# A change to a kernel

A Trainium2 kernel in Tile for eight cores. Each change is traced through the code before it is run; then its result is given, and at the end why.

## The inputs

From the reference program:

~~~python
kernel_name = 'mk_decoder_preln_d1_seqx_r8_6ad89b'
~~~

The reference program's inputs, by name, type and shape, before any split over the cores:

~~~text
x: bfloat16 [16, 128, 256]
ctx_2048: bfloat16 [16, 128, 256]
L0_attn_q_a_w: bfloat16 [256, 192]
L0_attn_q_a_ln_w: bfloat16 [192]
L0_attn_q_b_w: bfloat16 [192, 6144]
L0_attn_kv_a_w: bfloat16 [256, 128]
L0_attn_kv_a_ln_w: bfloat16 [64]
L0_attn_kv_b_w: bfloat16 [64, 8192]
L0_attn_o_w: bfloat16 [4096, 256]
L0_xattn_time_decay: bfloat16 [256]
L0_xattn_time_first: bfloat16 [256]
L0_ffn_Wr: bfloat16 [256, 8]
L0_ffn_Wg: bfloat16 [8, 256, 176]
L0_ffn_Wu: bfloat16 [8, 256, 176]
L0_ffn_Wd: bfloat16 [8, 176, 256]
L0_ffn_Sg: bfloat16 [256, 704]
L0_ffn_Su: bfloat16 [256, 704]
L0_ffn_Sd: bfloat16 [704, 256]
L0_ffn_Wsg: bfloat16 [256, 1]
~~~

## The kernel

This version passes the check below.

~~~python
import numpy as np
import ml_dtypes
from concourse import mybir
import concourse.bass as bass
F32 = mybir.dt.float32
BF16 = mybir.dt.bfloat16
ACT = mybir.ActivationFunctionType
ALU = mybir.AluOpType
AX = mybir.AxisListType
GROUPS = [list(range(8))]
NEG = -1.0e30
A8 = ("core_a", "core_b", "hbm")
def input_shard_spec():
    return {
        "x": (A8, None, None),
        "ctx_2048": (A8, None, None),
        "L0_attn_q_b_w": (None, A8),
        "L0_attn_kv_b_w": (None, A8),
        "L0_attn_o_w": (A8, None),
    }
def _tables():
    t = np.arange(128, dtype=np.float64)
    inv = 1.0 / 10000.0 ** (np.arange(0, 64, 2, dtype=np.float64) / 64)
    ang = t[:, None] * inv[None, :]
    cos, sin = np.cos(ang), np.sin(ang)
    f32 = np.concatenate([np.eye(128), cos, cos, -sin, sin], axis=1).astype(np.float32)
    bf = np.concatenate([np.eye(128), np.tile(cos.T, (4, 1)), np.tile(sin.T, (4, 1))], axis=1)
    sel = np.zeros((9, 17 * 128))
    for f in range(1408):
        sel[f // 176, f] = 0.5
    sel[8, 1408:2112] = 0.5
    return f32, bf.astype(ml_dtypes.bfloat16), sel.astype(ml_dtypes.bfloat16)
def kernel(tc, ins, outs):
    nc = tc.nc
    out = outs[0]
    g = lambda n: ins["L0_" + n][tuple(slice(None) for _ in ins["L0_" + n].shape)]
    tabf_np, tabb_np, sel_np = _tables()
    tabf_d = nc.inline_tensor(tabf_np, name="tabf")
    tabb_d = nc.inline_tensor(tabb_np, name="tabb")
    sel_d = nc.inline_tensor(sel_np, name="seltab")
    with (
        tc.sbuf_pool(name="w", bufs=1) as W,
        tc.sbuf_pool(name="s2", bufs=2) as S2,
        tc.sbuf_pool(name="s3", bufs=3) as S3,
        tc.sbuf_pool(name="s4", bufs=4) as S4,
        tc.psum_pool(name="psc", bufs=4) as PSC,
        tc.psum_pool(name="ppt", bufs=1) as PPT,
        tc.psum_pool(name="ppo", bufs=1) as PPO,
        tc.psum_pool(name="pmm", bufs=2) as PMM,
    ):
        def mmt(shape, dt=F32):
            return PMM.tile(shape, dt, tag="mm", name="mm")
        def sct(shape, dt=F32):
            return PSC.tile(shape, dt, tag="sc", name="sc")
        qb = W.tile([96, 2, 768], BF16, name="qb")
        kvb = W.tile([64, 4, 256], BF16, name="kvb")
        ow = W.tile([128, 4, 256], BF16, name="ow")
        tabb = W.tile([128, 384], BF16, name="tabb")
        tabf = W.tile([128, 256], F32, name="tabf")
        xs = W.tile([128, 2, 256], BF16, name="xs")
        wa = W.tile([128, 2, 320], BF16, name="wa")
        nc.sync.dma_start(out=qb[:], in_=g("attn_q_b_w").rearrange("(k p) n -> p k n", p=96))
        nc.scalar.dma_start(out=tabb[:], in_=tabb_d[:, :])
        nc.scalar.dma_start(out=kvb[:], in_=g("attn_kv_b_w").rearrange("r (h n) -> r h n", h=4))
        nc.sync.dma_start(out=xs[:], in_=ins["x"][:, :, :].rearrange("b t c -> t b c"))
        nc.scalar.dma_start(out=ow[:], in_=g("attn_o_w").rearrange("(h p) n -> p h n", p=128))
        nc.sync.dma_start(out=wa[:, :, 0:192], in_=g("attn_q_a_w").rearrange("(p k) n -> p k n", k=2))
        nc.scalar.dma_start(out=wa[:, :, 192:320], in_=g("attn_kv_a_w").rearrange("(p k) n -> p k n", k=2))
        nc.gpsimd.dma_start(out=tabf[:], in_=tabf_d[:, :])
        qln = W.tile([96, 2], BF16, name="qln")
        nc.sync.dma_start(out=qln[:], in_=g("attn_q_a_ln_w").rearrange("(k p) -> p k", p=96), allow_slow_non_contiguous=True)
        kln = W.tile([128, 64], BF16, name="kln")
        nc.scalar.dma_start(out=kln[:], in_=g("attn_kv_a_ln_w").unsqueeze(0).to_broadcast([128, 64]))
        cx = W.tile([128, 2, 256], BF16, name="cx")
        nc.sync.dma_start(out=cx[:], in_=ins["ctx_2048"][:, :, :].rearrange("b t c -> t b c"))
        tdb = W.tile([128, 2, 2], BF16, name="tdb")
        nc.scalar.dma_start(out=tdb[:, 0, :], in_=g("xattn_time_decay").rearrange("(p k) -> p k", k=2))
        nc.scalar.dma_start(out=tdb[:, 1, :], in_=g("xattn_time_first").rearrange("(p k) -> p k", k=2))
        wr = W.tile([128, 2, 9], BF16, name="wr")
        nc.sync.dma_start(out=wr[:, :, 0:8], in_=g("ffn_Wr").rearrange("(p k) n -> p k n", k=2), allow_slow_non_contiguous=True)
        nc.sync.dma_start(out=wr[:, :, 8:9], in_=g("ffn_Wsg").rearrange("(p k) n -> p k n", k=2), allow_slow_non_contiguous=True)
        sel = W.tile([128, 17, 128], BF16, name="sel")
        nc.gpsimd.memset(sel[:], 0.0)
        nc.scalar.dma_start(out=sel[0:9], in_=sel_d[:, :].rearrange("e (j f) -> e j f", j=17))
        wg = W.tile([128, 2, 2176], BF16, name="wg")
        wu = W.tile([128, 2, 2176], BF16, name="wu")
        wd = W.tile([128, 17, 256], BF16, name="wd")
        nc.gpsimd.memset(wg[:, :, 2112:2176], 0.0)
        nc.gpsimd.memset(wu[:, :, 2112:2176], 0.0)
        nc.gpsimd.memset(wd[64:128, 16, :], 0.0)
        def load_ffn(after):
            ds = []
            for (dst, rt, sh) in ((wg, "ffn_Wg", "ffn_Sg"), (wu, "ffn_Wu", "ffn_Su")):
                for k in range(2):
                    ds.append(nc.sync.dma_start(
                        out=dst[:, k, 0:1408].rearrange("p (e f) -> p e f", e=8),
                        in_=g(rt).rearrange("e (p k) f -> k p e f", k=2)[k],
                    ))
                ds.append(nc.sync.dma_start(out=dst[:, :, 1408:2112], in_=g(sh).rearrange("(p k) f -> p k f", k=2)))
            ds.append(nc.sync.dma_start(out=wd[:, 0:11, :], in_=g("ffn_Wd").rearrange("e f n -> (e f) n").rearrange("(j p) n -> p j n", p=128)))
            ds.append(nc.sync.dma_start(out=wd[:, 11:16, :], in_=g("ffn_Sd")[0:640, :].rearrange("(j p) n -> p j n", p=128)))
            ds.append(nc.sync.dma_start(out=wd[0:64, 16, :], in_=g("ffn_Sd")[640:704, :]))
            for d in ds:
                tc.add_manual_dep(d.ins, after.ins.name, mybir.DependencyInfo(mybir.DependencyClass.Sync, mybir.DependencyReason.DATA), reason="weights after the exchange")
        identb = tabb[:, 0:128]
        cosT = tabb[:, 128:256]
        sinT = tabb[:, 256:384]
        identf = tabf[:, 0:128]
        cosK = tabf[:, 128:192]
        sinK = tabf[:, 192:256]
        mineR = W.tile([96, 2, 4, 64], BF16, name="mineR")
        mineL = W.tile([96, 2, 4, 64], BF16, name="mineL")
        mineV = W.tile([128, 2, 256], BF16, name="mineV")
        allR = W.tile([96, 8, 2, 4, 64], BF16, name="allR")
        allL = W.tile([96, 8, 2, 4, 64], BF16, name="allL")
        allV = W.tile([128, 8, 2, 256], BF16, name="allV")
        qT = W.tile([128, 4, 2, 96], BF16, name="qT")
        kvT = W.tile([128, 2, 4, 64], BF16, name="kvT")
        qb4 = qb[:].rearrange("p k (h n) -> p k h n", h=4)
        nc.vector.tensor_copy(mineR[:], qb4[:, :, :, 128:192])
        ps = sct([128, 4, 2, 96], BF16)
        for h in range(4):
            for k in range(2):
                nc.tensor.transpose(ps[:, h, k, :], qb[:, k, h * 192:h * 192 + 128], identb[0:96, 0:96])
        nc.vector.tensor_copy(qT[:], ps[:])
        ps = sct([128, 2, 4, 64], BF16)
        for h in range(4):
            for v in range(2):
                nc.tensor.transpose(ps[:, v, h, :], kvb[:, h, v * 128:v * 128 + 128], identb[0:64, 0:64])
        nc.vector.tensor_copy(kvT[:], ps[:])
        pw = mmt([96, 2, 4, 64])
        for h in range(4):
            for k in range(2):
                nc.tensor.matmul(pw[:, k, h, :], lhsT=qT[:, h, k, :], rhs=kvT[:, 0, h, :], start=True, stop=True)
        nc.vector.tensor_copy(mineL[:], pw[:])
        pv = mmt([128, 2, 256])
        for h in range(4):
            r0 = 64 * (h % 2)
            nc.tensor.matmul(pv[r0:r0 + 64, h // 2, :], lhsT=kvT[:, 1, h, :], rhs=ow[:, h, :], start=True, stop=True)
        load_ffn(nc.scalar.copy(mineV[:], pv[:]))
        fl = lambda t, p: t.rearrange(p)
        with tc.collective(replica_groups=GROUPS, shared_outs=[allR[:], allL[:], allV[:]], sems=3) as cc:
            sems = cc.sems
            incs = []
            for (dst, src, p, sem) in ((allR, mineR, "k h n", sems[0]), (allL, mineL, "k h n", sems[1]), (allV, mineV, "k n", sems[2])):
                incs.append(cc.remote_dma_broadcast_einops(
                    dst[:].rearrange("p r %s -> p r (%s)" % (p, p)), src[:].rearrange("p %s -> p (%s)" % (p, p)),
                    remote_sem=sem, repeat="R p f -> S p R f"))
            for (dst, sem, inc) in zip((allR, allL, allV), sems, incs):
                cc.wait_inc(sem, inc, acquire=[dst[:]])
        tdf = W.tile([128, 2, 2], F32, name="tdf")
        nc.vector.tensor_copy(tdf[:], tdb[:])
        wrf = W.tile([128, 2, 9], F32, name="wrf")
        nc.vector.tensor_copy(wrf[:], wr[:])
        wdec = W.tile([128, 2], F32, name="wdec")
        nc.scalar.activation(wdec[:], tdf[:, 0, :], ACT.Exp)
        nc.vector.tensor_scalar(out=wdec[:], in0=wdec[:], scalar1=-1.0, scalar2=None, op0=ALU.mult)
        qlnf = W.tile([96, 2], F32, name="qlnf")
        nc.vector.tensor_scalar(out=qlnf[:], in0=qln[:], scalar1=192.0 ** -0.5, scalar2=None, op0=ALU.mult)
        mhalf = W.tile([128, 4], F32, name="mhalf")
        nc.gpsimd.memset(mhalf[:], -0.5)
        def rsq(dst, src, eps, n):
            tmp = S2.tile([128, 4], F32, name="rsqtmp")
            nc.vector.tensor_scalar(out=tmp[:, 0:n], in0=src, scalar1=eps, scalar2=None, op0=ALU.add)
            nc.gpsimd.tensor_tensor(out=dst, in0=tmp[:, 0:n], in1=mhalf[:, 0:n], op=ALU.pow)
        def layernorm(src, dst, nm):
            st = S2.tile([128, 6], F32, name="st_" + nm)
            nc.vector.bn_stats(out=st[:], in_=src)
            mv = S2.tile([128, 2], F32, name="mv_" + nm)
            nc.vector.bn_aggr(out=mv[:], in_=st[:])
            rs = S2.tile([128, 1], F32, name="rs_" + nm)
            rsq(rs[:], mv[:, 1:2], 1e-5, 1)
            nc.vector.tensor_scalar(out=dst, in0=src, scalar1=mv[:, 0:1], scalar2=rs[:], op0=ALU.subtract, op1=ALU.mult)
        qaT = W.tile([96, 2, 2, 128], BF16, name="qaT")
        CK = W.tile([128, 2, 65], BF16, name="CK")
        KT = W.tile([128, 2, 3, 128], BF16, name="KT")
        vT = W.tile([128, 2, 2, 128], F32, name="vT")
        nc.gpsimd.memset(CK[:, :, 64:65], 1.0)
        st = W.tile([128, 2, 6], F32, name="stA")
        mv = W.tile([128, 2, 2], F32, name="mvA")
        rs = W.tile([128, 2], F32, name="rsA")
        xn = W.tile([128, 2, 256], BF16, name="xnA")
        for b in range(2):
            nc.vector.bn_stats(out=st[:, b, :], in_=xs[:, b, :])
            nc.vector.bn_aggr(out=mv[:, b, :], in_=st[:, b, :])
        rsq(rs[:], mv[:, :, 1], 1e-5, 2)
        pt = sct([128, 2, 2, 128], BF16)
        for b in range(2):
            nc.vector.tensor_scalar(out=xn[:, b, :], in0=xs[:, b, :], scalar1=mv[:, b, 0:1], scalar2=rs[:, b:b + 1], op0=ALU.subtract, op1=ALU.mult)
            for k in range(2):
                nc.tensor.transpose(pt[:, b, k, :], xn[:, b, k::2], identb)
        xnT = W.tile([128, 2, 2, 128], BF16, name="xnT")
        nc.vector.tensor_copy(xnT[:], pt[:])
        ss = W.tile([128, 2, 2], F32, name="ssA")
        sc = W.tile([128, 2, 2], F32, name="sclA")
        pqs = []
        for b in range(2):
            pq = PSC.tile([128, 320], F32, tag="sc", name="sc")
            pqs.append(pq)
            for k in range(2):
                nc.tensor.matmul(pq[:], lhsT=xnT[:, b, k, :], rhs=wa[:, k, :], start=(k == 0), stop=(k == 1))
            junk = S2.tile([128, 192], BF16, name="junk")
            nc.scalar.activation(junk[:], pq[:, 0:192], ACT.Square, scale=192.0 ** -0.5, accum_out=ss[:, b, 0:1])
            nc.scalar.activation(junk[:, 0:64], pq[:, 192:256], ACT.Square, scale=0.125, accum_out=ss[:, b, 1:2])
        rsq(sc[:].rearrange("p b a -> p (b a)"), ss[:].rearrange("p b a -> p (b a)"), 1e-6, 4)
        qa = W.tile([128, 2, 192], BF16, name="qaA")
        ptq = sct([96, 2, 2, 128], BF16)
        for b in range(2):
            nc.scalar.activation(qa[:, b, :], pqs[b][:, 0:192], ACT.Copy, scale=sc[:, b, 0:1])
            for k in range(2):
                nc.tensor.transpose(ptq[:, k, b, :], qa[:, b, 96 * k:96 * k + 96], identb)
        for k in range(2):
            nc.scalar.activation(qaT[:, k, :, :], ptq[:, k, :, :], ACT.Copy, scale=qlnf[:, k:k + 1])
        kd = W.tile([128, 2, 3, 2, 64], BF16, name="kdA")
        for b in range(2):
            pq = pqs[b]
            nc.vector.scalar_tensor_tensor(out=kd[:, b, 0, 0, :], in0=pq[:, 192:256], scalar=sc[:, b, 1:2], in1=kln[:], op0=ALU.mult, op1=ALU.mult)
            r1 = S2.tile([128, 64], F32, name="r1")
            r2 = S2.tile([128, 64], F32, name="r2")
            nc.vector.tensor_tensor(out=r1[:], in0=pq[:, 256:320], in1=cosK, op=ALU.mult)
            nc.vector.tensor_tensor(out=r2[:, 0:32], in0=pq[:, 288:320], in1=sinK[:, 0:32], op=ALU.mult)
            nc.vector.tensor_tensor(out=r2[:, 32:64], in0=pq[:, 256:288], in1=sinK[:, 32:64], op=ALU.mult)
            nc.vector.tensor_tensor(out=kd[:, b, 1, 0, :], in0=r1[:], in1=r2[:], op=ALU.add)
            nc.vector.tensor_copy(kd[:, b, 2, 0, 0:32], kd[:, b, 1, 0, 32:64])
            nc.vector.tensor_scalar(out=kd[:, b, 2, 0, 32:64], in0=kd[:, b, 1, 0, 0:32], scalar1=-1.0, scalar2=None, op0=ALU.mult)
            nc.gpsimd.tensor_copy(CK[:, b, 0:64], kd[:, b, 0, 0, :])
            nc.gpsimd.tensor_copy(kd[:, b, :, 1, :], kd[:, b, :, 0, :])
            pt = PPT.tile([128, 3, 128], BF16, tag="pt", name="pt")
            for j in range(3):
                nc.tensor.transpose(pt[:, j, :], kd[:, b, j, :, :].rearrange("p a d -> p (a d)"), identb)
            nc.vector.tensor_copy(KT[:, b, :, :], pt[:])
        pt = sct([128, 2, 2, 128], BF16)
        for b in range(2):
            for k in range(2):
                nc.tensor.transpose(pt[:, b, k, :], cx[:, b, k::2], identb)
        nc.scalar.copy(vT[:], pt[:])
        Qlat = W.tile([128, 16, 256], BF16, name="Qlat")
        Qc = W.tile([128, 16, 256], BF16, name="Qc")
        Qs = W.tile([128, 16, 256], BF16, name="Qs")
        RC = W.tile([128, 2, 32], F32, name="RC")
        def proj(dst, src, R):
            for hp in range(2):
                for k in range(2):
                    nc.tensor.matmul(
                        dst[:, hp], lhsT=src[:, R, k, 2 * hp:2 * hp + 2, :].rearrange("p h n -> p (h n)"), rhs=qaT[:, k, :, :],
                        start=(k == 0), stop=(k == 1))
        def qrope(R):
            pX = sct([128, 2, 2, 128])
            proj(pX, allR, R)
            for (dst, tab) in ((Qc, cosT), (Qs, sinT)):
                nc.vector.tensor_tensor(
                    out=dst[:, 2 * R:2 * R + 2, :].rearrange("p a (b t) -> p (a b) t", b=2), in0=pX[:].rearrange("p a b t -> p (a b) t"),
                    in1=tab.unsqueeze(1).to_broadcast([128, 4, 128]), op=ALU.mult)
        def qlat(R):
            pL = mmt([128, 2, 256])
            proj(pL, allL, R)
            nc.scalar.copy(Qlat[:, 2 * R:2 * R + 2, :], pL[:])
        oT = W.tile([128, 2, 16, 128], BF16, name="oT")
        PTs, ons = {}, {}
        def scores(b, gi):
            sps = [sct([128, 4, 128]) for _ in range(2)]
            for j, Qx in enumerate((Qlat, Qc, Qs)):
                for par in range(2):
                    r0 = 64 * par
                    nc.tensor.matmul(sps[par][:], lhsT=KT[r0:r0 + 64, b, j, :], rhs=Qx[r0:r0 + 64, 4 * gi:4 * gi + 4, b * 128:b * 128 + 128],
                                     start=(j == 0), stop=(j == 2))
            for par in range(2):
                PT = S4.tile([128, 4, 128], BF16, name="PT")
                nc.scalar.activation(PT[:], sps[par][:], ACT.Exp)
                nc.gpsimd.affine_select(out=PT[:], in_=PT[:], pattern=[[0, 4], [1, 128]], base=0, channel_multiplier=-1, compare_op=ALU.is_ge, fill=0.0)
                PTs[b, gi, par] = PT
        def pv_(b, gi):
            on = S3.tile([128, 4, 2, 64], BF16, name="on")
            ons[b, gi] = on
            for par in range(2):
                PT = PTs[b, gi, par]
                po = mmt([128, 4, 65])
                for i in range(4):
                    nc.tensor.matmul(po[:, i, :], lhsT=PT[:, i, :], rhs=CK[:, b, :], start=True, stop=True)
                rc = RC[:, b, gi * 8 + par * 4:gi * 8 + par * 4 + 4]
                nc.vector.reciprocal(rc, po[:, :, 64])
                nc.vector.tensor_tensor(out=on[:, :, par, :], in0=po[:, :, 0:64], in1=rc.unsqueeze(2).to_broadcast([128, 4, 64]), op=ALU.mult)
        def otr(b, gi):
            on = ons[b, gi]
            pt = PPT.tile([128, 4, 128], BF16, tag="pt", name="pt")
            for i in range(4):
                nc.tensor.transpose(pt[:, i, :], on[:, i, :, :].rearrange("p a d -> p (a d)"), identb)
            nc.vector.tensor_copy(oT[:, b, 4 * gi:4 * gi + 4, :], pt[:])
        xn2T = W.tile([128, 2, 2, 128], BF16, name="xn2T")
        x2 = W.tile([128, 2, 256], F32, name="x2")
        CT = W.tile([128, 2, 128], BF16, name="CT")
        C9s = [W.tile([128, 128], BF16, name="C9_%d" % b) for b in range(2)]
        for b in range(2):
            nc.gpsimd.memset(C9s[b][:], 0.0)
        def post(b):
            def bnk(shape, dt=F32):
                if b == 0:
                    return PPO.tile(shape, dt, tag="po", name="po")
                return PPT.tile(shape, dt, tag="pt", name="pt")
            pp = bnk([128, 256])
            for pr in range(16):
                nc.tensor.matmul(pp[:], lhsT=oT[:, b, pr, :], rhs=allV[:, pr // 2, pr % 2, :], start=(pr == 0), stop=(pr == 15))
            x1 = S2.tile([128, 256], F32, name="x1")
            nc.vector.tensor_tensor(out=x1[:], in0=pp[:], in1=xs[:, b, :], op=ALU.add)
            kn = S2.tile([128, 256], F32, name="kn")
            layernorm(x1[:], kn[:], "x")
            pk = bnk([128, 2, 128])
            for k in range(2):
                nc.tensor.transpose(pk[:, k, :], kn[:, k::2], identf)
            kT = S2.tile([128, 2, 128], F32, name="kT")
            nc.scalar.copy(kT[:], pk[:])
            PP = S2.tile([128, 2, 129], F32, name="PP")
            AA = S2.tile([128, 2, 129], F32, name="AA")
            BB = S2.tile([128, 2, 129], F32, name="BB")
            nc.gpsimd.memset(PP[:, :, 0:1], -1e38)
            nc.gpsimd.memset(AA[:, :, 0:1], 0.0)
            nc.gpsimd.memset(BB[:, :, 0:1], 0.0)
            for k in range(2):
                nc.vector.tensor_tensor_scan(out=PP[:, k, 1:129], data0=wdec[:, k:k + 1].to_broadcast([128, 128]), data1=kT[:, k, :], initial=-1e38, op0=ALU.add, op1=ALU.max)
            D = S2.tile([128, 4, 2, 128], F32, name="D")
            Q = S2.tile([128, 2, 128], F32, name="Q")
            prev, cur = PP[:, :, 0:128], PP[:, :, 1:129]
            for k in range(2):
                nc.vector.scalar_tensor_tensor(out=D[:, 0, k, :], in0=PP[:, k, 0:128], scalar=wdec[:, k:k + 1], in1=PP[:, k, 1:129], op0=ALU.add, op1=ALU.subtract)
            nc.vector.tensor_tensor(out=D[:, 1], in0=kT[:], in1=cur, op=ALU.subtract)
            E = S2.tile([128, 4, 2, 128], F32, name="E")
            nc.scalar.activation(E[:, 0:2], D[:, 0:2], ACT.Exp)
            for k in range(2):
                nc.vector.scalar_tensor_tensor(out=Q[:, k, :], in0=kT[:, k, :], scalar=tdf[:, 1, k:k + 1], in1=PP[:, k, 0:128], op0=ALU.add, op1=ALU.max)
            nc.vector.tensor_tensor(out=D[:, 2], in0=prev, in1=Q[:], op=ALU.subtract)
            for k in range(2):
                nc.vector.scalar_tensor_tensor(out=D[:, 3, k, :], in0=kT[:, k, :], scalar=tdf[:, 1, k:k + 1], in1=Q[:, k, :], op0=ALU.add, op1=ALU.subtract)
            nc.scalar.activation(E[:, 2:4], D[:, 2:4], ACT.Exp)
            AV = S2.tile([128, 2, 128], F32, name="AV")
            nc.vector.tensor_tensor(out=AV[:], in0=E[:, 1], in1=vT[:, b], op=ALU.mult)
            for k in range(2):
                nc.vector.tensor_tensor_scan(out=AA[:, k, 1:129], data0=E[:, 0, k, :], data1=AV[:, k, :], initial=0.0, op0=ALU.mult, op1=ALU.add)
                nc.vector.tensor_tensor_scan(out=BB[:, k, 1:129], data0=E[:, 0, k, :], data1=E[:, 1, k, :], initial=0.0, op0=ALU.mult, op1=ALU.add)
            n1 = S2.tile([128, 2, 128], F32, name="n1")
            n2 = S2.tile([128, 2, 128], F32, name="n2")
            d1 = S2.tile([128, 2, 128], F32, name="d1")
            nc.gpsimd.tensor_tensor(out=n2[:], in0=E[:, 3], in1=vT[:, b], op=ALU.mult)
            nc.vector.tensor_tensor(out=n1[:], in0=E[:, 2], in1=AA[:, :, 0:128], op=ALU.mult)
            nc.vector.tensor_tensor(out=n1[:], in0=n1[:], in1=n2[:], op=ALU.add)
            nc.vector.tensor_tensor(out=d1[:], in0=E[:, 2], in1=BB[:, :, 0:128], op=ALU.mult)
            nc.vector.tensor_tensor(out=d1[:], in0=d1[:], in1=E[:, 3], op=ALU.add)
            y = S2.tile([128, 2, 128], F32, name="y")
            nc.vector.reciprocal(d1[:], d1[:])
            nc.vector.tensor_tensor(out=y[:], in0=n1[:], in1=d1[:], op=ALU.mult)
            py = bnk([128, 128, 2])
            for k in range(2):
                nc.tensor.transpose(py[:, :, k], y[:, k, :], identf)
            nc.vector.tensor_tensor(out=x2[:, b, :], in0=py[:].rearrange("p c k -> p (c k)"), in1=x1[:], op=ALU.add)
            xn2 = S2.tile([128, 256], F32, name="xn2")
            layernorm(x2[:, b, :], xn2[:], "f")
            pt = bnk([128, 2, 128])
            for k in range(2):
                nc.tensor.transpose(pt[:, k, :], xn2[:, k::2], identf)
            xf = S2.tile([128, 2, 128], F32, name="xf")
            nc.vector.tensor_copy(xf[:], pt[:])
            nc.scalar.copy(xn2T[:, :, b, :], pt[:])
            pr_ = bnk([128, 9])
            for k in range(2):
                nc.tensor.matmul(pr_[:], lhsT=xf[:, k, :], rhs=wrf[:, k, :], start=(k == 0), stop=(k == 1))
            lg = S2.tile([128, 9], F32, name="lg")
            nc.vector.tensor_copy(lg[:], pr_[:])
            m8 = S2.tile([128, 8], F32, name="m8")
            nc.vector.max(out=m8[:], in_=lg[:, 0:8])
            nmx = S2.tile([128, 1], F32, name="nmx")
            nc.vector.tensor_scalar(out=nmx[:], in0=m8[:, 0:1], scalar1=-1.0, scalar2=None, op0=ALU.mult)
            ex = S2.tile([128, 9], F32, name="ex")
            sm = S2.tile([128, 2], F32, name="sm")
            nc.scalar.activation(ex[:, 0:8], lg[:, 0:8], ACT.Exp, bias=nmx[:], accum_out=sm[:, 0:1])
            nc.scalar.activation(sm[:, 1:2], lg[:, 8:9], ACT.Exp, scale=-1.0)
            nc.vector.tensor_scalar(out=sm[:, 1:2], in0=sm[:, 1:2], scalar1=1.0, scalar2=None, op0=ALU.add)
            rcp = S2.tile([128, 2], F32, name="rcp")
            nc.vector.reciprocal(rcp[:], sm[:])
            C9 = C9s[b]
            msk = S2.tile([128, 8], F32, name="msk")
            nc.vector.tensor_scalar(out=msk[:], in0=lg[:, 0:8], scalar1=m8[:, 1:2], scalar2=rcp[:, 0:1], op0=ALU.is_ge, op1=ALU.mult)
            nc.vector.tensor_tensor(out=C9[:, 0:8], in0=ex[:, 0:8], in1=msk[:], op=ALU.mult)
            nc.vector.tensor_copy(C9[:, 8:9], rcp[:, 1:2])
            pt = bnk([128, 128], BF16)
            nc.tensor.transpose(pt[:], C9[:], identb)
            nc.scalar.copy(CT[:, b, :], pt[:])
        hT = W.tile([128, 17, 2, 128], BF16, name="hT")
        fin = W.tile([128, 2, 256], BF16, name="fin")
        allO = W.tile([128, 8, 2, 256], BF16, name="allO")
        def ffn(b):
            pd = mmt([128, 256])
            def up(j0):
                m = min(4, 17 - j0)
                pg, pu, pc = sct([128, 4, 128]), sct([128, 4, 128]), mmt([128, 4, 128])
                for (dst, w_) in ((pg, wg), (pu, wu)):
                    for i in range(m):
                        j = j0 + i
                        for k in range(2):
                            nc.tensor.matmul(dst[:, i, :], lhsT=w_[:, k, 128 * j:128 * j + 128], rhs=xn2T[:, k, b, :], start=(k == 0), stop=(k == 1))
                for i in range(m):
                    nc.tensor.matmul(pc[:, i, :], lhsT=sel[:, j0 + i, :], rhs=CT[:, b, :], start=True, stop=True)
                th = S3.tile([128, 4, 128], BF16, name="th")
                nc.scalar.activation(th[:, 0:m], pg[:, 0:m], ACT.Tanh, scale=0.5)
                cm = S3.tile([128, 4, 128], BF16, name="cm")
                nc.scalar.copy(cm[:, 0:m], pc[:, 0:m])
                sg = S3.tile([128, 4, 128], BF16, name="sg")
                nc.vector.scalar_tensor_tensor(out=sg[:, 0:m], in0=th[:, 0:m], scalar=1.0, in1=pg[:, 0:m], op0=ALU.add, op1=ALU.mult)
                gu = S3.tile([128, 4, 128], BF16, name="gu")
                nc.vector.tensor_tensor(out=gu[:, 0:m], in0=pu[:, 0:m], in1=sg[:, 0:m], op=ALU.mult)
                nc.vector.tensor_tensor(out=hT[:, j0:j0 + m, b, :], in0=gu[:, 0:m], in1=cm[:, 0:m], op=ALU.mult)
            def down(j0):
                for j in range(j0, min(j0 + 4, 17)):
                    nc.tensor.matmul(pd[:], lhsT=hT[:, j, b, :], rhs=wd[:, j, :], start=(j == 0), stop=(j == 16))
            up(0)
            for j0 in range(4, 17, 4):
                up(j0)
                down(j0 - 4)
            down(16)
            nc.vector.tensor_tensor(out=fin[:, b, :], in0=pd[:], in1=x2[:, b, :], op=ALU.add)
        def prj(gi):
            for R in (2 * gi, 2 * gi + 1):
                qrope(R)
            for R in (2 * gi, 2 * gi + 1):
                qlat(R)
        prj(0)
        for s in range(6):
            if s < 4:
                scores(0, s)
            if s < 3:
                prj(s + 1)
            if 0 <= s - 1 < 4:
                pv_(0, s - 1)
            if 0 <= s - 2:
                otr(0, s - 2)
        post(0)
        for s in range(6):
            if s < 4:
                scores(1, s)
            if 0 <= s - 1 < 4:
                pv_(1, s - 1)
            if 0 <= s - 2:
                otr(1, s - 2)
        post(1)
        ffn(0)
        ffn(1)
        with tc.collective(replica_groups=GROUPS, shared_outs=[allO[:]], sems=1) as cc:
            (so,) = cc.sems
            io = cc.remote_dma_broadcast_einops(
                allO[:].rearrange("p r b n -> p r (b n)"), fin[:].rearrange("p b n -> p (b n)"), remote_sem=so, repeat="R p f -> S p R f")
            cc.wait_inc(so, io, acquire=[allO[:]])
        nc.sync.dma_start(out=out[:, :, :].rearrange("(r b) t c -> t r b c", r=8), in_=allO[:])
~~~

## The check

Each version is built for the chip and then run in the instruction-level simulator with its race detector on. The run must end, and the outputs must be finite and agree with the reference within bounds. A version can fail by a data race, a semaphore race, a deadlock, NaN or inf, wrong values, a read of memory that it has not written, or a refusal by the build. The simulator fills memory that was never written with NaN and refuses most reads of bytes that still belong to an earlier tile. Tile gives a tile its slot at its first write; tiles of one tag take their slots in the order in which the code first writes them, while other ready work may be reordered; a deadlock over slots is found when the kernel is built.

## Change 1, to the kernel above

~~~diff
--- before.py
+++ after.py
@@ -52,6 +52,19 @@
             return PMM.tile(shape, dt, tag="mm", name="mm")
         def sct(shape, dt=F32):
             return PSC.tile(shape, dt, tag="sc", name="sc")
+        allR = W.tile([128, 8, 2, 4, 64], BF16, name="allR")
+        allL = W.tile([128, 8, 2, 4, 64], BF16, name="allL")
+        allV = W.tile([128, 8, 2, 256], BF16, name="allV")
+        qaT = W.tile([128, 2, 2, 128], BF16, name="qaT")
+        nc.vector.memset(allR[96:128], 0.0)
+        nc.vector.memset(allL[96:128], 0.0)
+        nc.vector.memset(qaT[96:128], 0.0)
+        mhalf = W.tile([128, 4], F32, name="mhalf")
+        nc.gpsimd.memset(mhalf[:], -0.5)
+        one4 = W.tile([128, 4], F32, name="one4")
+        nc.gpsimd.memset(one4[:], 1.0)
+        warm_ = W.tile([128, 4], F32, name="warmpow")
+        nc.gpsimd.tensor_tensor(out=warm_[:], in0=one4[:], in1=mhalf[:], op=ALU.pow)
         qb = W.tile([96, 2, 768], BF16, name="qb")
         kvb = W.tile([64, 4, 256], BF16, name="kvb")
         ow = W.tile([128, 4, 256], BF16, name="ow")
@@ -80,14 +93,9 @@
         nc.sync.dma_start(out=wr[:, :, 0:8], in_=g("ffn_Wr").rearrange("(p k) n -> p k n", k=2), allow_slow_non_contiguous=True)
         nc.sync.dma_start(out=wr[:, :, 8:9], in_=g("ffn_Wsg").rearrange("(p k) n -> p k n", k=2), allow_slow_non_contiguous=True)
         sel = W.tile([128, 17, 128], BF16, name="sel")
-        nc.gpsimd.memset(sel[:], 0.0)
-        nc.scalar.dma_start(out=sel[0:9], in_=sel_d[:, :].rearrange("e (j f) -> e j f", j=17))
         wg = W.tile([128, 2, 2176], BF16, name="wg")
         wu = W.tile([128, 2, 2176], BF16, name="wu")
         wd = W.tile([128, 17, 256], BF16, name="wd")
-        nc.gpsimd.memset(wg[:, :, 2112:2176], 0.0)
-        nc.gpsimd.memset(wu[:, :, 2112:2176], 0.0)
-        nc.gpsimd.memset(wd[64:128, 16, :], 0.0)
         def load_ffn(after):
             ds = []
             for (dst, rt, sh) in ((wg, "ffn_Wg", "ffn_Sg"), (wu, "ffn_Wu", "ffn_Su")):
@@ -108,12 +116,20 @@
         identf = tabf[:, 0:128]
         cosK = tabf[:, 128:192]
         sinK = tabf[:, 192:256]
+        def rsq(dst, src, eps, n):
+            tmp = S2.tile([128, 4], F32, name="rsqtmp")
+            nc.vector.tensor_scalar(out=tmp[:, 0:n], in0=src, scalar1=eps, scalar2=None, op0=ALU.add)
+            nc.gpsimd.tensor_tensor(out=dst, in0=tmp[:, 0:n], in1=mhalf[:, 0:n], op=ALU.pow)
+        st = W.tile([128, 2, 6], F32, name="stA")
+        mv = W.tile([128, 2, 2], F32, name="mvA")
+        rs = W.tile([128, 2], F32, name="rsA")
+        for b in range(2):
+            nc.vector.bn_stats(out=st[:, b, :], in_=xs[:, b, :])
+            nc.vector.bn_aggr(out=mv[:, b, :], in_=st[:, b, :])
+        rsq(rs[:], mv[:, :, 1], 1e-5, 2)
         mineR = W.tile([96, 2, 4, 64], BF16, name="mineR")
         mineL = W.tile([96, 2, 4, 64], BF16, name="mineL")
         mineV = W.tile([128, 2, 256], BF16, name="mineV")
-        allR = W.tile([96, 8, 2, 4, 64], BF16, name="allR")
-        allL = W.tile([96, 8, 2, 4, 64], BF16, name="allL")
-        allV = W.tile([128, 8, 2, 256], BF16, name="allV")
         qT = W.tile([128, 4, 2, 96], BF16, name="qT")
         kvT = W.tile([128, 2, 4, 64], BF16, name="kvT")
         qb4 = qb[:].rearrange("p k (h n) -> p k h n", h=4)
@@ -137,32 +153,17 @@
         for h in range(4):
             r0 = 64 * (h % 2)
             nc.tensor.matmul(pv[r0:r0 + 64, h // 2, :], lhsT=kvT[:, 1, h, :], rhs=ow[:, h, :], start=True, stop=True)
-        load_ffn(nc.scalar.copy(mineV[:], pv[:]))
+        nc.scalar.copy(mineV[:], pv[:])
         fl = lambda t, p: t.rearrange(p)
         with tc.collective(replica_groups=GROUPS, shared_outs=[allR[:], allL[:], allV[:]], sems=3) as cc:
             sems = cc.sems
             incs = []
-            for (dst, src, p, sem) in ((allR, mineR, "k h n", sems[0]), (allL, mineL, "k h n", sems[1]), (allV, mineV, "k n", sems[2])):
+            for (dst, src, p, sem) in ((allR[0:96], mineR, "k h n", sems[0]), (allL[0:96], mineL, "k h n", sems[1]), (allV[:], mineV, "k n", sems[2])):
                 incs.append(cc.remote_dma_broadcast_einops(
-                    dst[:].rearrange("p r %s -> p r (%s)" % (p, p)), src[:].rearrange("p %s -> p (%s)" % (p, p)),
+                    dst.rearrange("p r %s -> p r (%s)" % (p, p)), src[:].rearrange("p %s -> p (%s)" % (p, p)),
                     remote_sem=sem, repeat="R p f -> S p R f"))
             for (dst, sem, inc) in zip((allR, allL, allV), sems, incs):
                 cc.wait_inc(sem, inc, acquire=[dst[:]])
-        tdf = W.tile([128, 2, 2], F32, name="tdf")
-        nc.vector.tensor_copy(tdf[:], tdb[:])
-        wrf = W.tile([128, 2, 9], F32, name="wrf")
-        nc.vector.tensor_copy(wrf[:], wr[:])
-        wdec = W.tile([128, 2], F32, name="wdec")
-        nc.scalar.activation(wdec[:], tdf[:, 0, :], ACT.Exp)
-        nc.vector.tensor_scalar(out=wdec[:], in0=wdec[:], scalar1=-1.0, scalar2=None, op0=ALU.mult)
-        qlnf = W.tile([96, 2], F32, name="qlnf")
-        nc.vector.tensor_scalar(out=qlnf[:], in0=qln[:], scalar1=192.0 ** -0.5, scalar2=None, op0=ALU.mult)
-        mhalf = W.tile([128, 4], F32, name="mhalf")
-        nc.gpsimd.memset(mhalf[:], -0.5)
-        def rsq(dst, src, eps, n):
-            tmp = S2.tile([128, 4], F32, name="rsqtmp")
-            nc.vector.tensor_scalar(out=tmp[:, 0:n], in0=src, scalar1=eps, scalar2=None, op0=ALU.add)
-            nc.gpsimd.tensor_tensor(out=dst, in0=tmp[:, 0:n], in1=mhalf[:, 0:n], op=ALU.pow)
         def layernorm(src, dst, nm):
             st = S2.tile([128, 6], F32, name="st_" + nm)
             nc.vector.bn_stats(out=st[:], in_=src)
@@ -171,19 +172,11 @@
             rs = S2.tile([128, 1], F32, name="rs_" + nm)
             rsq(rs[:], mv[:, 1:2], 1e-5, 1)
             nc.vector.tensor_scalar(out=dst, in0=src, scalar1=mv[:, 0:1], scalar2=rs[:], op0=ALU.subtract, op1=ALU.mult)
-        qaT = W.tile([96, 2, 2, 128], BF16, name="qaT")
         CK = W.tile([128, 2, 65], BF16, name="CK")
         KT = W.tile([128, 2, 3, 128], BF16, name="KT")
         vT = W.tile([128, 2, 2, 128], F32, name="vT")
         nc.gpsimd.memset(CK[:, :, 64:65], 1.0)
-        st = W.tile([128, 2, 6], F32, name="stA")
-        mv = W.tile([128, 2, 2], F32, name="mvA")
-        rs = W.tile([128, 2], F32, name="rsA")
         xn = W.tile([128, 2, 256], BF16, name="xnA")
-        for b in range(2):
-            nc.vector.bn_stats(out=st[:, b, :], in_=xs[:, b, :])
-            nc.vector.bn_aggr(out=mv[:, b, :], in_=st[:, b, :])
-        rsq(rs[:], mv[:, :, 1], 1e-5, 2)
         pt = sct([128, 2, 2, 128], BF16)
         for b in range(2):
             nc.vector.tensor_scalar(out=xn[:, b, :], in0=xs[:, b, :], scalar1=mv[:, b, 0:1], scalar2=rs[:, b:b + 1], op0=ALU.subtract, op1=ALU.mult)
@@ -201,7 +194,10 @@
                 nc.tensor.matmul(pq[:], lhsT=xnT[:, b, k, :], rhs=wa[:, k, :], start=(k == 0), stop=(k == 1))
             junk = S2.tile([128, 192], BF16, name="junk")
             nc.scalar.activation(junk[:], pq[:, 0:192], ACT.Square, scale=192.0 ** -0.5, accum_out=ss[:, b, 0:1])
-            nc.scalar.activation(junk[:, 0:64], pq[:, 192:256], ACT.Square, scale=0.125, accum_out=ss[:, b, 1:2])
+            last = nc.scalar.activation(junk[:, 0:64], pq[:, 192:256], ACT.Square, scale=0.125, accum_out=ss[:, b, 1:2])
+        load_ffn(last)
+        qlnf = W.tile([96, 2], F32, name="qlnf")
+        nc.vector.tensor_scalar(out=qlnf[:], in0=qln[:], scalar1=192.0 ** -0.5, scalar2=None, op0=ALU.mult)
         rsq(sc[:].rearrange("p b a -> p (b a)"), ss[:].rearrange("p b a -> p (b a)"), 1e-6, 4)
         qa = W.tile([128, 2, 192], BF16, name="qaA")
         ptq = sct([96, 2, 2, 128], BF16)
@@ -210,7 +206,7 @@
             for k in range(2):
                 nc.tensor.transpose(ptq[:, k, b, :], qa[:, b, 96 * k:96 * k + 96], identb)
         for k in range(2):
-            nc.scalar.activation(qaT[:, k, :, :], ptq[:, k, :, :], ACT.Copy, scale=qlnf[:, k:k + 1])
+            nc.scalar.activation(qaT[0:96, k, :, :], ptq[:, k, :, :], ACT.Copy, scale=qlnf[:, k:k + 1])
         kd = W.tile([128, 2, 3, 2, 64], BF16, name="kdA")
         for b in range(2):
             pq = pqs[b]
@@ -247,9 +243,15 @@
         def qrope(R):
             pX = sct([128, 2, 2, 128])
             proj(pX, allR, R)
+            if R % 2:
+                X = S2.tile([128, 4, 128], BF16, name="X")
+                nc.scalar.copy(X[:], pX[:].rearrange("p a b t -> p (a b) t"))
+                src = X[:]
+            else:
+                src = pX[:].rearrange("p a b t -> p (a b) t")
             for (dst, tab) in ((Qc, cosT), (Qs, sinT)):
                 nc.vector.tensor_tensor(
-                    out=dst[:, 2 * R:2 * R + 2, :].rearrange("p a (b t) -> p (a b) t", b=2), in0=pX[:].rearrange("p a b t -> p (a b) t"),
+                    out=dst[:, 2 * R:2 * R + 2, :].rearrange("p a (b t) -> p (a b) t", b=2), in0=src,
                     in1=tab.unsqueeze(1).to_broadcast([128, 4, 128]), op=ALU.mult)
         def qlat(R):
             pL = mmt([128, 2, 256])
@@ -286,6 +288,18 @@
             for i in range(4):
                 nc.tensor.transpose(pt[:, i, :], on[:, i, :, :].rearrange("p a d -> p (a d)"), identb)
             nc.vector.tensor_copy(oT[:, b, 4 * gi:4 * gi + 4, :], pt[:])
+        nc.gpsimd.memset(sel[:], 0.0)
+        nc.scalar.dma_start(out=sel[0:9], in_=sel_d[:, :].rearrange("e (j f) -> e j f", j=17))
+        nc.gpsimd.memset(wg[:, :, 2112:2176], 0.0)
+        nc.gpsimd.memset(wu[:, :, 2112:2176], 0.0)
+        nc.gpsimd.memset(wd[64:128, 16, :], 0.0)
+        tdf = W.tile([128, 2, 2], F32, name="tdf")
+        nc.vector.tensor_copy(tdf[:], tdb[:])
+        wrf = W.tile([128, 2, 9], F32, name="wrf")
+        nc.vector.tensor_copy(wrf[:], wr[:])
+        wdec = W.tile([128, 2], F32, name="wdec")
+        nc.scalar.activation(wdec[:], tdf[:, 0, :], ACT.Exp)
+        nc.vector.tensor_scalar(out=wdec[:], in0=wdec[:], scalar1=-1.0, scalar2=None, op0=ALU.mult)
         xn2T = W.tile([128, 2, 2, 128], BF16, name="xn2T")
         x2 = W.tile([128, 2, 256], F32, name="x2")
         CT = W.tile([128, 2, 128], BF16, name="CT")
@@ -345,8 +359,7 @@
             nc.vector.tensor_tensor(out=d1[:], in0=E[:, 2], in1=BB[:, :, 0:128], op=ALU.mult)
             nc.vector.tensor_tensor(out=d1[:], in0=d1[:], in1=E[:, 3], op=ALU.add)
             y = S2.tile([128, 2, 128], F32, name="y")
-            nc.vector.reciprocal(d1[:], d1[:])
-            nc.vector.tensor_tensor(out=y[:], in0=n1[:], in1=d1[:], op=ALU.mult)
+            nc.gpsimd.tensor_tensor(out=y[:], in0=n1[:], in1=d1[:], op=ALU.divide)
             py = bnk([128, 128, 2])
             for k in range(2):
                 nc.tensor.transpose(py[:, :, k], y[:, k, :], identf)
@@ -406,7 +419,8 @@
                 nc.vector.scalar_tensor_tensor(out=sg[:, 0:m], in0=th[:, 0:m], scalar=1.0, in1=pg[:, 0:m], op0=ALU.add, op1=ALU.mult)
                 gu = S3.tile([128, 4, 128], BF16, name="gu")
                 nc.vector.tensor_tensor(out=gu[:, 0:m], in0=pu[:, 0:m], in1=sg[:, 0:m], op=ALU.mult)
-                nc.vector.tensor_tensor(out=hT[:, j0:j0 + m, b, :], in0=gu[:, 0:m], in1=cm[:, 0:m], op=ALU.mult)
+                eng = nc.gpsimd if b == 0 else nc.vector
+                eng.tensor_tensor(out=hT[:, j0:j0 + m, b, :], in0=gu[:, 0:m], in1=cm[:, 0:m], op=ALU.mult)
             def down(j0):
                 for j in range(j0, min(j0 + 4, 17)):
                     nc.tensor.matmul(pd[:], lhsT=hT[:, j, b, :], rhs=wd[:, j, :], start=(j == 0), stop=(j == 16))
~~~

### Trace

1. The hunks, in order.
 - Top: `allR`, `allL` and `qaT` become 128 rows. Rows 96:128 get `nc.vector.memset`. `mhalf` moves up, and `one4` and `warm_` with a pow on gpsimd are new.
 - Memsets of `sel`, `wg`, `wu`, `wd` and the `sel` DMA leave the front.
 - `rsq`, `stA`, `mvA`, `rsA` and the `bn_stats` loop move ahead of the weight products.
 - `load_ffn` moves from the `mineV` copy to `last`, an ACT Square.
 - The collective writes `allR[0:96]` and `allL[0:96]`. The acquire still names `dst[:]`.
 - `qlnf`, `tdf`, `wrf` and `wdec` move later. The `qaT` activation writes `qaT[0:96]`.
 - `qrope`: odd R copies PSUM into `X` (S2, new tag).
 - The removed memsets, the `sel` DMA and the small casts reappear before `xn2T`.
 - `post`: reciprocal and multiply become a gpsimd `ALU.divide`.
 - `ffn`: for b == 0 the `hT` product runs on gpsimd.

2. Shapes of the widened contraction. `proj` reads `src[:, R, k, 2*hp:2*hp+2, :]`, now 128 rows by 2·64 = 128 columns, against `qaT[:, k, :, :]`, 128 rows by 256. For R=0, k=0, hp=0 the output is `dst[:, 0]`, [128, 256] fp32 = 1024 bytes; hp=1 ends at byte 2048, so it stays in one bank. R=7 is the same. Could an unwritten row reach the array? Rows 0:96 of `allR` come from eight senders over all `8*2*4*64` columns. Rows 96:128 come from `nc.vector.memset(allR[96:128], 0.0)`, every column. `qaT` rows 0:96 come from the two activations (k=0, 1), and rows 96:128 from its memset. Zero times zero adds zero, so sums over 96 rows are unchanged and no NaN enters.

3. Legality of these writes. Start partition 96 with 32 rows is one quadrant. The ACT write `qaT[0:96, k, :, :]` takes `ptq[:, k, :, :]`, 96 rows, and scale `qlnf[:, k:k+1]`, 96 rows. Shapes agree.

4. Exchange. Do a peer's writes collide with the local memset? Peers write `allR[0:96]`; the memset covers 96:128, and these bytes are disjoint. The sender's `src[:]` has 96 rows and matches `allR[0:96]`; `allV[:]` and `mineV` have 128. `dst.rearrange` is now called on an AP, since each tuple entry is already sliced; the later zip uses the tiles, with `dst[:]`. The memsets precede the collective in the code, and `shared_outs=[allR[:], allL[:], allV[:]]` names the whole tiles, so Tile's WAW tracking places them ahead. Each `cc.wait_inc(sem, inc, acquire=[dst[:]])` then covers rows 0:128, and PE reads follow it. Three semaphores with one increment each are unchanged. How the collective handles a shared tile only partly filled by peers is not printed; the declared region is a superset of both writes.

5. Moved statistics. `bn_stats` reads `xs`, whose DMA is issued earlier. `rsq` uses `mhalf`, now memset at the top. Do `st`, `mv`, `rs` survive until `xn`? Names bound in between, such as `ps`, `pw`, `pv`, `qT`, `r0`, `dst`, `src`, `p`, `sem`, `sems`, `incs`, `inc`, do not include `st`, `mv` or `rs`; `layernorm` has locals of its own. So `mv[:, b, 0:1]` and `rs[:, b:b+1]` are the right tiles. First writes of tag `rsqtmp` keep the order rsA, sclA, then layernorms.

6. `load_ffn(last)`. After the loop `last` is the b=1 Square. It needs `pq`, `xnT`, `wa` and `xs`, none of which depend on FFN weights, so the manual edge makes no cycle. Later on the sync queue stands only the output DMA. The dependency shapes timing only; reads of `wg`, `wu`, `wd` follow the DMAs by Tile's tracking.

7. Delayed memsets. The first writes of `wg` are now DMAs on columns 0:2112; the memset fills 2112:2176 on gpsimd. Could it erase data? 1408 + 704 = 2112, so it starts past the end. `wd[64:128, 16, :]` against DMA `wd[0:64, 16, :]` is disjoint too. `sel[:]` zero then `sel[0:9]` DMA overlap, in that code order, giving a tracked WAW. All stand before `ffn` in the code. Should overlap tracking make the wg memset wait for weight DMAs, gpsimd idles, but those DMAs wait on `last`, which needs no later gpsimd work: `rsq(sc)` comes after it.

8. Moved small tiles. `qlnf` is written before the `qaT` activation. `tdf`, `wrf`, `wdec` are written before `post(0)` is called, and `post` reads them. `qln`, `tdb`, `wr` are loaded at the start.

9. `qrope`. For R=0 the source is PSUM as before. For R=1, `X` gets 4·128 values from ACT, then two DVE multiplies read `X` and `tab` in SBUF, both from partition 0, so no differing quadrants. R=1, 3, 5, 7 rotate two slots; R=5 waits for R=1's DVE reads, which come earlier in the code. Does the extra bf16 rounding matter? `Qc` and `Qs` are bf16 already; another relative error of about 2^-9 in half the rope queries is of the same size as existing roundings.

10. Space. W: 137,920 B plus 64 for `one4` and `warm_`. S2: 24,032 per slot plus 1,024 for `X`, twice = 50,112. S3: 15,360. S4: 4,096. The total is 207,552 against about 212,992 usable, so it fits. PSUM tags remain 4+1+1+2 = 8 banks, with the same allocation order.

11. `ALU.divide` on gpsimd: `n1`, `d1`, `y` are fp32 SBUF tiles [128, 2, 128]; no PSUM operand. Can `d1` be zero? At t=0 `PP[:, :, 0:1]` is -1e38, so E[:, 2] is 0, while Q equals kT plus the bonus, so E[:, 3] is 1 and d1 is 1. Later either E[:, 2] or E[:, 3] is 1, and BB holds at least one exponent term of order one. The Trainium skill does not say which ALU ops gpsimd's tensor_tensor takes; the printed kernel uses pow there, so refusal of divide stays a small risk.

12. `hT` on gpsimd: `gu` and `cm` are bf16 SBUF. For j0=0, 4, 8, 12, m=4; for j0=16, m=1, output `hT[:, 16:17, 0, :]`. Gpsimd never touches `pu` or `pg`. `down(j0-4)` on PE reads after, a tracked RAW. `warm_` computes 1.0^-0.5 = 1 from written tiles.

13. Weighing. The riskiest access is the 128-row read of `allR`; the memset of `allR[96:128]` with the acquire of `dst[:]` closes it. Second is gpsimd divide. No certain fault emerged; a pass is forecast.

Verdict before the run: it passes the check (chance of passing: 85 in 100).

### Result

The version was refused by the build.

~~~text
AssertionError: tensor_tensor on nc.gpsimd: divide with in0 dt.float32, in1 dt.float32 and out dt.float32 has no Pool-engine datapath: with a floating-point out the Pool engine runs only pow, or add, subtract and mult on floating-point inputs (neuron-cc: NCC_IBIR766 "the Pool engine only supports pow/add/subtract/mult for float TensorTensor", or NCC_IXCG966 / NCC_IXCG083 when in0 is a 32- or 64-bit integer); use nc.vector.tensor_tensor
~~~

## Trying a fix

Steps 11 and 13 of the trace named this as the open risk: the build's message refuses divide on nc.gpsimd because in0, in1 and out are all dt.float32, and those are n1, d1 and y in post. It lists pow, add, subtract and mult as what remains, so the quotient needs another form or engine.

~~~diff
--- before.py
+++ after.py
@@ -360,5 +360,6 @@
             nc.vector.tensor_tensor(out=d1[:], in0=d1[:], in1=E[:, 3], op=ALU.add)
             y = S2.tile([128, 2, 128], F32, name="y")
-            nc.gpsimd.tensor_tensor(out=y[:], in0=n1[:], in1=d1[:], op=ALU.divide)
+            nc.vector.reciprocal(d1[:], d1[:])
+            nc.gpsimd.tensor_tensor(out=y[:], in0=n1[:], in1=d1[:], op=ALU.mult)
             py = bnk([128, 128, 2])
             for k in range(2):
~~~

The reciprocal runs on VectorE as in the passing kernel, and the fp32 mult on gpsimd is in the message's list, so half of the moved work stays there. The other gpsimd tensor_tensor calls use pow or mult on floating-point inputs. No tile is added, so the space total stays. The refusal may have hidden a later fault, such as the 128-row acquire over a 96-row push or the two-writer tiles; the traced ranges are disjoint or, for `sel`, ordered by a tracked WAW, which leaves a pass likely. Chance of passing: 82 in 100.

The patched version passed the check.

The run confirms that a VectorE reciprocal and a Pool mult pass the build and the check; the patched version was not run on a chip. It cures the fault for the check by removing the refused operation. It gives up the part of the change that took the reciprocal off VectorE, while the multiply stays on gpsimd. The printed code has no other divide to mend. The other hunks passed together, and none was tested alone.

## Why change 1 failed

The deciding rule comes from the build's message: with a floating-point out, the Pool engine's `tensor_tensor` has a datapath for a short list of operations, and the quotient is not on it. Before the change these lines were safe because `post` took the reciprocal and the product on `nc.vector`. Values, shapes and synchronization play no part in the refusal.

On a chip. The build refuses this version, so no program exists and nothing reaches a chip.

The trace in hindsight. Step 11 found the right line but weighed it wrongly. It checked dtype, memory and a zero divisor, and then let "the printed kernel uses pow there" shrink the question to "a small risk". Pow being accepted says nothing about divide: legality on an engine goes operation by operation.

The printed code gave a signal but not the rule. The passing kernel had only pow and mult as Pool `tensor_tensor` operations and kept this quotient as a VectorE reciprocal and multiply, so divide was the one new operation among those calls. The list itself had to be known.

Step 13 ranked the 128-row read of `allR` above it, although the code closes that read with the memset, and the patched version passed with that read in place. Step 12 checked the `hT` product without asking whether Pool runs its operation; mult is permitted, as the run of the patched version bears out.

To carry over. When a change moves arithmetic to `nc.gpsimd.tensor_tensor` with a floating-point output, check the operation itself against what Pool runs: pow, or add, subtract and mult on floating-point inputs, and not divide. Another operation already accepted on that engine is no evidence for the new one.
